# A change to a kernel

A Trainium2 kernel in Tile for eight cores. Each change is traced through the code before it is run; then its result is given, and at the end why.

## The inputs

From the reference program:

~~~python
kernel_name = 'mk_decoder_postln_d1_seqx_r8_92580d'
~~~

The reference program's inputs, by name, type and shape, before any split over the cores:

~~~text
x: bfloat16 [32, 56, 128]
ctx_1024: bfloat16 [32, 1500, 128]
L0_attn_w_qkv: bfloat16 [128, 384]
L0_attn_proj_matrix: bfloat16 [16, 8, 32]
L0_attn_w_out: bfloat16 [128, 128]
L0_attn_b_out: bfloat16 [128]
L0_xattn_Wq: bfloat16 [128, 128]
L0_xattn_bq: bfloat16 [128]
L0_xattn_Wk: bfloat16 [128, 128]
L0_xattn_bk: bfloat16 [128]
L0_xattn_Wv: bfloat16 [128, 128]
L0_xattn_bv: bfloat16 [128]
L0_xattn_Wo: bfloat16 [128, 128]
L0_xattn_bo: bfloat16 [128]
L0_ffn_W1: bfloat16 [128, 512]
L0_ffn_b1: bfloat16 [512]
L0_ffn_quantum_phases: bfloat16 [512]
L0_ffn_quantum_weights_real: bfloat16 [512]
L0_ffn_quantum_weights_imag: bfloat16 [512]
L0_ffn_W2: bfloat16 [512, 128]
L0_ffn_b2: bfloat16 [128]
~~~

## The kernel

This version passes the check below. Parts that the changes do not touch are left out, as marked.

~~~python
import contextlib
import numpy as np
import ml_dtypes
import concourse.bass as bass
from concourse import mybir
BF = mybir.dt.bfloat16
F32 = mybir.dt.float32
ACT = mybir.ActivationFunctionType
ALU = mybir.AluOpType
ENG = mybir.EngineType
NQ = 56
NB = 4
KC = 125
NC = 12
TP = 2
EPS = 1e-5
MAGIC = 12582912.0
TWO_PI = float(2.0 * np.pi)
SCALE = float(1.0 / np.sqrt(8.0))
def input_shard_spec():
    core = ("core_a", "core_b", "hbm")
    return {"x": (core, None, None), "ctx_1024": (core, None, None)}
def _constants():
# ... lines 24 to 26 left out
    pmask = (p // 8 == np.arange(16)[None]).astype(np.float32)
    hmask = (p % 64 // 8 == np.arange(8)[None]).astype(np.float32)
    eps = np.float32(1e-8)
    parts = []
# ... lines 31 to 35 left out
    zep[0:3] = np.array(parts)[:, None]
    return np.concatenate([ident, kvmask, pmask, zep, hmask], 1).astype(ml_dtypes.bfloat16)
def _selections():
    m = np.arange(64)
    sel = np.zeros((128, 4, 64))
    for s in range(2):
        mine = m[m // 8 % 2 == s]
        sel[32 * (mine // 16) + mine % 16, s, mine] = 1
        sel[32 * (mine // 16) + 16 + mine % 16, 2 + s, mine] = 1
    return sel.reshape(128, 256).astype(ml_dtypes.bfloat16)
def kernel(tc, ins, outs):
# ... lines 47 to 51 left out
    with contextlib.ExitStack() as es:
        one = es.enter_context(tc.tile_pool(name="one", bufs=1))
        wk = es.enter_context(tc.tile_pool(name="wk", bufs=3))
        pp = es.enter_context(tc.tile_pool(name="pp", bufs=5))
        ps_o = es.enter_context(tc.tile_pool(name="ps_o", bufs=1, space=bass.MemoryType.PSUM))
        ps_m = es.enter_context(tc.tile_pool(name="ps_m", bufs=3, space=bass.MemoryType.PSUM))
        head = es.enter_context(contextlib.ExitStack())
        ps_h = head.enter_context(tc.tile_pool(name="ps_h", bufs=4, space=bass.MemoryType.PSUM))
        es.enter_context(tc.manual_schedule(engines={ENG.PE, ENG.Activation, ENG.DVE, ENG.Pool, ENG.SP}))
        tiles = []
        def mtile(shape, dtype, tag, name):
            tiles.append(name)
            return ps_m.tile(shape, dtype, tag=tag, name=name)
        def mm(o, l, r, start=True, stop=True, **kw):
            return nc.tensor.matmul(o, l, r, start=start, stop=stop, skip_group_check=True, **kw)
        def mmc(o, l, r, start=True, stop=True):
            m = l.shape[-1]
            for j in range(0, m, 32):
                e = min(j + 32, m)
                mm(o[j:e], l[:, j:e], r, start, stop)
        def vcopy(o, i):
            return nc.vector.tensor_copy(out=o, in_=i)
        def acopy(o, i):
            return nc.scalar.copy(out=o, in_=i)
        def flat(t):
            return t.rearrange("p a b -> p (a b)")
        xt = one.tile([128, 2, 128], BF, name="xt")
        nc.vector.memset(xt[:], 0.0)
        xv = x.rearrange("(a b) n d -> b n a d", b=2)
        csa = one.tile([128, 216], BF, name="csa")
        ident, kvmask, pmask = csa[:, 0:128], csa[:, 128:160], csa[:, 160:176]
        zep, hmask = csa[:, 176:208], csa[:, 208:216]
        wqkv = one.tile([128, 384], BF, name="wqkv")
        proj = one.tile([128, 32], BF, name="proj")
        wraw = one.tile([128, 4, 128], BF, name="wraw")
        wout = one.tile([128, 128], BF, name="wout")
        w1 = one.tile([128, 512], BF, name="w1")
        w2 = one.tile([128, 4, 128], BF, name="w2")
        rows = one.tile([32, 128], BF, name="rows")
        brow = one.tile([128, 3, 128], BF, name="brow")
        b1row = one.tile([128, 512], BF, name="b1row")
        nc.vector.memset(rows[:], 0.0)
        nc.vector.memset(brow[:], 0.0)
        KEY = [0, 0, 0, 4]
        cT = [one.tile([128, 1504], BF, name=f"cT{b}") for b in range(NB)]
        kT = [one.tile([128, 1500], BF, name=f"kT{b}") for b in range(NB)]
        wT = one.tile([128, 4, 128], BF, name="wT")
        wvT, wqT, woT, wkT = (wT[:, i, :] for i in range(4))
        vv = [one.tile([128, NC, 8, 32], BF, name=f"vv{b}") for b in range(NB)]
        va = [one.tile([128, 4, 64], BF, name=f"va{b}") for b in range(NB)]
        def rows_of(b):
            return slice(64 * (b % 2), 64 * (b % 2) + NQ)
        crows = ctx.rearrange("b k d -> (b k) d")
        def load_ctx(b, lo, hi):
            r = 1500 * b - KEY[b]
            nc.sync.dma_start_transpose(out=cT[b][:, lo:hi], in_=crows[r + lo:r + hi])
        def load_w(e, i, n):
            e.dma_start(out=wraw[:, i, :], in_=ins["L0_xattn_" + n][:, :])
        nc.scalar.preload_act_table_set("natural_log_exp_and_others")
        nc.sync.dma_start(out=csa[:], in_=ca[:, :])
        nc.sync.dma_start(out=xt[0:NQ], in_=xv[0])
        nc.gpsimd.dma_start(out=xt[64:64 + NQ], in_=xv[1])
        nc.gpsimd.dma_start(out=proj[:], in_=ins["L0_attn_proj_matrix"].rearrange("h d f -> (h d) f"))
        nc.sync.dma_start(out=wqkv[:], in_=ins["L0_attn_w_qkv"][:, :])
        load_w(nc.gpsimd, 3, "Wk")
        load_w(nc.gpsimd, 0, "Wv")
        load_w(nc.gpsimd, 1, "Wq")
        nc.gpsimd.dma_start(out=brow[0:1, 0, :], in_=ins["L0_attn_b_out"][None, :])
        nc.gpsimd.dma_start(out=rows[0:1, :], in_=ins["L0_xattn_bq"][None, :])
        load_ctx(0, 0, 752)
        load_ctx(0, 752, 1504)
        nc.sync.dma_start(out=wout[:], in_=ins["L0_attn_w_out"][:, :])
        nc.sync.dma_start(out=rows[1:2, :], in_=ins["L0_xattn_bv"][None, :])
        for i, n in enumerate(("quantum_phases", "quantum_weights_real", "quantum_weights_imag")):
            nc.sync.dma_start(out=rows[4 + 4 * i:8 + 4 * i, :], in_=ins["L0_ffn_" + n].rearrange("(c p) -> c p", p=128))
        load_ctx(1, 0, 1504)
        load_w(nc.sync, 2, "Wo")
        load_ctx(2, 0, 1504)
        load_ctx(3, 0, 1504)
        nc.sync.dma_start(out=brow[0:1, 1, :], in_=ins["L0_xattn_bo"][None, :])
        nc.sync.dma_start(out=brow[0:1, 2, :], in_=ins["L0_ffn_b2"][None, :])
        for b in range(4):
            nc.gpsimd.memset(vv[b][:, :, :, 16:32], 1.0)
        for b in (2, 3):
            nc.gpsimd.memset(va[b][:], 0.0)
            nc.gpsimd.memset(va[b][rows_of(b), :, 32:64], 1.0)
        nc.gpsimd.memset(b1row[:], 0.0)
        mhalf = one.tile([128, 1], F32, name="mhalf")
        nc.vector.memset(mhalf[:], -0.5)
        magic = one.tile([128, 1], F32, name="magic")
        nc.vector.memset(magic[:], MAGIC)
        epsc = one.tile([128, 1], F32, name="epsc")
        nc.vector.memset(epsc[:], EPS)
        ones = one.tile([128, 128], BF, name="ones")
        nc.vector.memset(ones[:], 1.0)
        for b in range(2):
            nc.vector.memset(va[b][:], 0.0)
            nc.vector.memset(va[b][rows_of(b), :, 32:64], 1.0)
        x1b = one.tile([128, 2, 128], BF, name="x1b")
        x2b = one.tile([128, 2, 128], BF, name="x2b")
        x2T = one.tile([128, 2, 128], BF, name="x2T")
        frac = one.tile([128, 2, 4, 128], F32, name="frac")
        ob = one.tile([128, 2, 128], BF, name="ob")
        mine = one.tile([128, 128], BF, name="mine")
        mine2 = one.tile([NQ, 128], BF, name="mine2")
        last = one.tile([NQ, 128], BF, name="last")
        got, got1, got2 = (one.tile([NQ // TP, 8, TP * 128], BF, name=f"got{b}") for b in range(3))
        hello = one.tile([NQ // TP, 8, TP * 2], BF, name="hello")
        gotl = one.tile([NQ // TP, 8, TP * 128], BF, name="gotl")
        nc.vector.memset(x1b[:], 0.0)
        pbd = one.tile([128, 16, 32], BF, name="pbd")
        vecs = one.tile([128, 32], F32, name="vecs")
        hmf, bqm = (one.tile([128, 8], F32, name=n) for n in ("hmf", "bqm"))
        qbd = [one.tile([128, 8, NQ], BF, name=f"qbd{b}") for b in range(NB)]
        ste = [one.tile([128, 9], F32, name=f"ste{i}") for i in range(4)]
        def rstd_eps(mv, sl):
            rs = wk.tile([128, 1], F32, tag="rs", name="rse")
            nc.gpsimd.tensor_tensor(out=rs[sl], in0=mv[sl, 1:2], in1=mhalf[sl], op=ALU.pow)
            return rs
        def rstd_of(mv, sl, on_act, name):
            rs = wk.tile([128, 1], F32, tag="rs", name="rs" + name)
            if on_act:
                nc.scalar.activation(out=rs[sl], in_=mv[sl, 1:2], func=ACT.Ln, bias=epsc[sl])
                nc.scalar.activation(out=rs[sl], in_=rs[sl], func=ACT.Exp, scale=-0.5)
            else:
                nc.gpsimd.tensor_scalar(out=rs[sl], in0=mv[sl, 1:2], scalar1=EPS, scalar2=None, op0=ALU.add)
                nc.gpsimd.tensor_tensor(out=rs[sl], in0=rs[sl], in1=mhalf[sl], op=ALU.pow)
            return rs
        def stats(r, sl, name):
            st = wk.tile([128, 6], F32, tag="st", name="st" + name)
            mv = wk.tile([128, 2], F32, tag="mv", name="mv" + name)
            nc.vector.bn_stats(out=st[sl], in_=r)
            nc.vector.bn_aggr(out=mv[sl], in_=st[sl])
            return mv
        def normed(o, py, sl, mv, rs):
            return nc.vector.tensor_scalar(out=o, in0=py, scalar1=mv[sl, 0:1], scalar2=rs[sl], op0=ALU.subtract, op1=ALU.mult)
        def transpose(o, i, col):
            k, m = i.shape[0], i.shape[-1]
            idn = ident[0:k, 0:k] if k == 128 or i.base_partition() == 0 else ident[64:64 + k, 64:64 + k]
            if not col:
                return nc.tensor.transpose(o, i, idn)
            for j in range(0, m, 32):
                e = min(j + 32, m)
                nc.tensor.transpose(o[j:e], i[:, j:e], idn)
        qf = [one.tile([128, 4, 128], BF, name=f"qf{a}") for a in range(2)]
        kfs = [None, None]
        def features(a, first):
            t_ = (lambda o, i: nc.tensor.transpose(o, i, ident)) if first else (lambda o, i: transpose(o, i, True))
            m_ = mm if first else mmc
            tile, tag = (ps_h.tile, "h") if first else (mtile, "m")
            px = tile([128, 128], BF, tag=tag, name="px")
            t_(px[:], xt[:, a, :])
            xT = wk.tile([128, 128], BF, tag="xT", name="xT")
            vcopy(xT[:], px[:])
            yield 70, 150, 0
            pq = tile([128, 2, 128], F32, tag=tag, name="pq")
            m_(pq[:, 0, :], wqkv[:, 128:256], xT[:])
            m_(pq[:, 1, :], wqkv[:, 0:128], xT[:])
            pv = tile([128, 128], F32, tag=tag, name="pv")
            m_(pv[:], xT[:], wqkv[:, 256:384])
            kqT = wk.tile([128, 2, 128], BF, tag="kqT", name="kqT")
            cp = acopy if first else vcopy
            cp(kqT[:], pq[:])
            for b in (2 * a, 2 * a + 1):
                s = rows_of(b)
                cp(va[b][s, :, 0:32], pv[s].rearrange("p (c j) -> p c j", c=4))
            yield 200, 750, 0
            ke = wk.tile([128, 512], BF, tag="ke", name="ke")
            kr = wk.tile([128, 512], BF, tag="kr", name="kr")
            qe = wk.tile([128, 4, 128], BF, tag="qe", name="qe")
            if first:
                pk = [ps_h.tile([128, 256], F32, tag="h", name="pk") for i in range(2)]
                for i in range(2):
                    mm(pk[i][:], kqT[:, 0, :], flat(pbd[:, 8 * i:8 * i + 8, :]))
            else:
                pk = tile([128, 512], F32, tag=tag, name="pk")
                m_(pk[:], kqT[:, 0, :], flat(pbd[:]))
                nc.scalar.activation(out=ke[:], in_=pk[:], func=ACT.Exp)
                yield 260, 0, 1500
                nc.vector.tensor_scalar(out=ke[:], in0=ke[:], scalar1=1.0, scalar2=None, op0=ALU.min)
                nc.vector.scalar_tensor_tensor(out=kr[:], in0=pk[:], scalar=1.0, in1=ke[:], op0=ALU.add, op1=ALU.max)
            pf = tile([128, 4, 128], F32, tag=tag, name="pf")
            for c in range(4):
                m_(pf[:, c, :], flat(pbd[:, 4 * c:4 * c + 4, :]), kqT[:, 1, :])
            if first:
                for i in range(2):
                    ci = slice(256 * i, 256 * i + 256)
                    nc.scalar.activation(out=ke[:, ci], in_=pk[i][:], func=ACT.Exp)
                    nc.vector.tensor_scalar(out=kr[:, ci], in0=pk[i][:], scalar1=0.0, scalar2=None, op0=ALU.max)
                nc.vector.tensor_scalar(out=ke[:], in0=ke[:], scalar1=1.0, scalar2=None, op0=ALU.min)
            ws = (slice(0, 64), slice(64, 128)) if first else (slice(0, 128),)
            for w in ws:
                nc.scalar.activation(out=qe[:, :, w], in_=pf[:, :, w], func=ACT.Exp)
            kfs[a] = (ke, kr) if first else (kr,)
            yield 270, 950, 600
            for w in ws:
                nc.vector.tensor_scalar(out=qe[:, :, w], in0=qe[:, :, w], scalar1=1.0, scalar2=None, op0=ALU.min)
                nc.vector.scalar_tensor_tensor(out=qf[a][:, :, w], in0=pf[:, :, w], scalar=1.0, in1=qe[:, :, w],
                                               op0=ALU.add, op1=ALU.max)
                yield 0, 950, 0
        def attend(b, first):
            a, h, sl = b // 2, 64 * (b % 2), rows_of(b)
            w = sl
            tile, tag = (ps_h.tile, "h") if first else (mtile, "m")
            m_ = mm if first else mmc
            pkv = tile([128, 8, 32], F32, tag=tag, name="pkv")
            for c in range(4):
                for i, f in enumerate(kfs[a]):
                    m_(flat(pkv[:, 2 * c:2 * c + 2, :]), f[:, 128 * c:128 * c + 128], va[b][:, c, :],
                       i == 0 and (not first or c == 0), i == len(kfs[a]) - 1)
            km = wk.tile([128, 8, 32], BF, tag="kvm", name="kvm")
            nc.vector.tensor_tensor(out=km[:], in0=pkv[:], in1=kvmask.unsqueeze(1).broadcast_to([128, 8, 32]),
                                    op=ALU.mult)
            yield 140, 340, 0
            pa = tile([128, 2, NQ], F32, tag=tag, name="pa")
            for c in range(4):
                mm(pa[32 * c:32 * c + 32, 1, :], zep, ones[:, 0:NQ], True, False)
            for t in (1, 0):
                for c in range(4):
                    mm(pa[32 * c:32 * c + 32, t, :], km[:, 2 * c + t, :], qf[a][:, c, w], False, True)
            zr = wk.tile([128, NQ], F32, tag="zr", name="zr")
            nc.vector.reciprocal(out=zr[:], in_=pa[:, 1, :])
            aT = wk.tile([128, NQ], BF, tag="aT", name="aT")
            nc.vector.tensor_tensor(out=aT[:], in0=pa[:, 0, :], in1=zr[:], op=ALU.mult)
            if first:
                py = tile([128, 128], F32, tag=tag, name="py")
                m_(py[sl], ones[:, 0:NQ], brow[:, 0, :], True, False)
                m_(py[sl], ident[:, sl], xt[:, a, :], False, False)
            yield 110, 680, 0
            if not first:
                py = tile([128, 128], F32, tag=tag, name="py")
                m_(py[sl], ones[:, 0:NQ], brow[:, 0, :], True, False)
                m_(py[sl], ident[:, sl], xt[:, a, :], False, False)
            m_(py[sl], aT[:], wout[:], False, True)
            mv = stats(py[sl], sl, "a")
            rs = rstd_of(mv, sl, first, "a")
            x1T = wk.tile([128, NQ], BF, tag="x1T", name="x1T")
            if first:
                yc = wk.tile([128, 128], BF, tag="yc", name="yca")
                dg = wk.tile([128, NQ], BF, tag="dg", name="dga")
                nc.vector.tensor_scalar(out=yc[sl], in0=py[sl], scalar1=mv[sl, 0:1], scalar2=None, op0=ALU.subtract)
                nc.vector.tensor_scalar(out=dg[sl], in0=ident[sl, sl], scalar1=rs[sl], scalar2=None, op0=ALU.mult)
                yield
                pt = tile([128, NQ], F32, tag=tag, name="pt")
                mm(pt[:], yc[sl], dg[sl])
                vcopy(x1T[:], pt[:])
                yield
                pq = [tile([128, NQ], F32, tag=tag, name=f"pq{i}") for i in range(2)]
                for i in (1, 0):
                    mm(pq[i][:], wqT, x1T[:])
                nc.vector.scalar_tensor_tensor(out=qbd[b][:, 0:5], in0=pq[0][:].unsqueeze(1).broadcast_to([128, 5, NQ]), scalar=vecs[:, 0:1],
                                               in1=hmask[:, 0:5].unsqueeze(2).broadcast_to([128, 5, NQ]), op0=ALU.add, op1=ALU.mult)
                for j in range(5, 8):
                    nc.scalar.activation(out=qbd[b][:, j], in_=pq[1][:], func=ACT.Identity, scale=hmf[:, j:j + 1], bias=bqm[:, j:j + 1])
                normed(x1b[sl, a, :], py[sl], sl, mv, rs)
                yield
                return
            yield 210, 400, 850
            normed(x1b[sl, a, :], py[sl], sl, mv, rs)
            yield 0, 320, 0
            pt = tile([128, 128], BF, tag=tag, name="pt")
            transpose(pt[:], x1b[:, a, :], True)
            vcopy(x1T[:], pt[:, sl])
            yield
            pq = tile([128, NQ], F32, tag=tag, name="pq")
            m_(pq[:], wqT, x1T[:])
            nc.vector.scalar_tensor_tensor(out=qbd[b][:], in0=pq[:].unsqueeze(1).broadcast_to([128, 8, NQ]), scalar=vecs[:, 0:1],
                                           in1=hmask.unsqueeze(2).broadcast_to([128, 8, NQ]), op0=ALU.add, op1=ALU.mult)
            yield
        def context(b, c):
            return cT[b][:, KEY[b] + KC * c:KEY[b] + KC * c + KC]
        def score(o, b, u, k, q, start=True, stop=True):
            h = slice(64 * u, 64 * u + 64)
            return mm(o, kT[b][h, k], flat(qbd[b][h, q]), start, stop)
        def keys(b, first):
            for g in range(3):
                p = (ps_h.tile if first else mtile)([128, 500], F32, tag="h" if first else "m", name="pk")
                (mm if first else mmc)(p[:], wkT, cT[b][:, KEY[b] + 500 * g:KEY[b] + 500 * g + 500])
                (acopy if first else vcopy)(kT[b][:, 500 * g:500 * g + 500], p[:])
                yield
        def values(b, first):
            for g in range(3):
                p = mtile([128, 4, 128], F32, tag="m", name="pvv")
                for c in range(4):
                    (mm if first else mmc)(p[:KC, c, :], context(b, 4 * g + c), wvT)
                (acopy if first else vcopy)(vv[b][:KC, 4 * g:4 * g + 4, :, 0:16],
                                            p[:KC].rearrange("k c (g d) -> k c g d", d=16))
                yield 270, 600, 0
        turnb = one.tile([128, 4, NQ], F32, name="turnb")
        recs = one.tile([128, 48 + NQ], F32, name="recs")
        nc.gpsimd.memset(recs[:], 1.0)
        cl = one.tile([128, 48 + NQ], F32, name="cl")
        good = one.tile([128, 48 + NQ], BF, name="good")
        def clip(w):
            nc.vector.tensor_scalar(out=cl[:, w], in0=recs[:, w], scalar1=1e25, scalar2=1e-25, op0=ALU.min, op1=ALU.max)
        def compare(w):
            nc.vector.tensor_tensor(out=good[:, w], in0=cl[:, w], in1=recs[:, w], op=ALU.is_equal)
        def after(b, po):
            a, h, sl = b // 2, 64 * (b % 2), rows_of(b)
            oc = wk.tile([128, 4, NQ], BF, tag="oc", name="oc")
            vcopy(flat(oc[:]), po)
            yield 0, 350, 0
            pot = mtile([128, 4, 4, 32], BF, tag="m", name="pot")
            for i in range(4):
                transpose(pot[sl, 2 * (i % 2) + i // 2].rearrange("p a b -> p (a b)"), oc[:, i, :], True)
# ... lines 357 to 359 left out
            for s in range(2):
                nc.vector.tensor_tensor(out=o5[:, :, :, s, :], in0=pot[sl, 2 * s:2 * s + 2, :, 8 * s:8 * s + 8],
                                        in1=rec[sl, 2 * s:2 * s + 2].unsqueeze(3).broadcast_to([NQ, 2, 4, 8]), op=ALU.mult)
            yield 270, 700, 0
            pt = mtile([128, 128], BF, tag="m", name="pto")
            transpose(pt[:], ob[:, a, :], True)
            oT = wk.tile([128, NQ], BF, tag="oT", name="oT")
            nc.vector.tensor_scalar(out=oT[:], in0=pt[:, sl], scalar1=vecs[:, 1:2], scalar2=None, op0=ALU.add)
            yield 70, 200, 0
            py = mtile([128, 128], F32, tag="m", name="pyx")
            m_ = mmc
            m_(py[sl], ones[:, 0:NQ], brow[:, 1, :], True, False)
            m_(py[sl], ident[:, sl], x1b[:, a, :], False, False)
            m_(py[sl], oT[:], woT, False, True)
# ... lines 374 to 377 left out
            yield 0, 320, 0
            pt = mtile([128, 128], BF, tag="m", name="ptx")
            transpose(pt[:], x2b[:, a, :], True)
            vcopy(x2T[:, a, sl], pt[:, sl])
            yield 70, 100, 0
            ph = mtile([128, 4, NQ], F32, tag="m", name="ph")
            for c in range(4):
                cs = slice(128 * c, 128 * c + 128)
                m_(ph[:, c, :], w1[:, cs], x2T[:, a, sl], True, True)
            t = wk.tile([128, 4, NQ], F32, tag="t", name="t")
            n = wk.tile([128, 4, NQ], F32, tag="n", name="n")
            e = nc.gpsimd
            nc.vector.scalar_tensor_tensor(out=t[:], in0=ph[:], scalar=0.1 / TWO_PI, in1=turnb[:], op0=ALU.mult, op1=ALU.add)
            e.tensor_scalar(out=n[:], in0=t[:], scalar1=MAGIC, scalar2=MAGIC, op0=ALU.add, op1=ALU.subtract)
            e.tensor_tensor(out=frac[:, a, :, sl], in0=t[:], in1=n[:], op=ALU.subtract)
            if b == 2:
# ... lines 394 to 396 left out
        def after_last(b, po):
            a, sl = b // 2, rows_of(b)
            oc = [wk.tile([128, 2, NQ], BF, tag=f"oc{r}", name=f"oc{r}") for r in range(2)]
            pv = po.rearrange("p (r s n) -> p r s n", r=2, s=2)
            vcopy(oc[0][:], pv[:, 0])
            vcopy(oc[1][:], pv[:, 1])
            py = ps_t.tile([128, 128], F32, tag="t", name="pyx")
            mm(py[sl], ones[:, 0:NQ], brow[:, 1, :], True, False)
            mm(py[sl], bvb[:], woT, False, False)
            mm(py[sl], ident[:, sl], x1b[:, a, :], False, False)
            yield
            pn = mtile([128, 2, NQ], F32, tag="m", name="pn")
            for r in range(2):
                for t in (1, 0):
# ... lines 411 to 415 left out
            oT = wk.tile([128, NQ], BF, tag="oT", name="oT")
            nc.vector.tensor_tensor(out=oT[:], in0=pn[:, 0, :], in1=rec, op=ALU.mult)
            yield
            mm(py[sl], oT[:], woT, False, True)
            nc.vector.bn_stats(out=ste[3][sl, 0:6], in_=py[sl])
            yield
            mv = wk.tile([128, 2], F32, tag="mv", name="mvx")
# ... lines 423 to 425 left out
            ph = [mtile([128, 2, NQ], F32, tag="m", name="ph0"), ps_o.tile([128, 512], F32, tag="o", name="ph1")[:, 0:2 * NQ].rearrange("p (c n) -> p c n", c=2)]
            for k in range(2):
                for i in range(2):
                    mm(ph[k][:], ident, turns[:, i, 2 * k:2 * k + 2].unsqueeze(2).broadcast_to([128, 2, NQ]), i == 0, False)
            yield
            yc = wk.tile([128, 128], BF, tag="yc", name="yc")
            dg = wk.tile([128, NQ], BF, tag="dg", name="dg")
            nc.vector.tensor_scalar(out=yc[sl], in0=py[sl], scalar1=mv[sl, 0:1], scalar2=None, op0=ALU.subtract)
            nc.vector.tensor_scalar(out=dg[sl], in0=ident[sl, sl], scalar1=rs[sl], scalar2=None, op0=ALU.mult)
            yield
            pt = mtile([128, NQ], F32, tag="m", name="ptx")
            mm(pt[:], yc[sl], dg[sl])
            vcopy(x2T[:, a, sl], pt[:])
            yield
            for c in range(4):
                mm(ph[c // 2][:, c % 2, :], w1s[:, 128 * c:128 * c + 128], x2T[:, a, sl], False, True)
            yield
            n = [wk.tile([128, 2, NQ], F32, tag=f"n{k}", name=f"n{k}") for k in range(2)]
            nc.vector.tensor_scalar(out=n[0][:], in0=ph[0][:], scalar1=MAGIC, scalar2=None, op0=ALU.add)
            nc.scalar.activation(out=n[1][:], in_=ph[1][:], func=ACT.Identity, bias=magic[:])
            nc.scalar.activation(out=x2b[sl, a, :], in_=yc[sl], func=ACT.Copy, scale=rs[sl])
            yield
            for k in range(2):
# ... lines 449 to 451 left out
        fl = one.tile([1, 1], mybir.dt.int32, name="fl")
        def count():
            clip(slice(48, 48 + NQ))
            yield
            compare(slice(48, 48 + NQ))
            yield
            pc = mtile([128, 48 + NQ], F32, tag="m", name="pc")
            mm(pc[0:1, :], ones[:, 0:1], good[:])
            yield
            nc.vector.tensor_reduce(out=fl[:], in_=pc[0:1, :], axis=mybir.AxisListType.X, op=ALU.min)
            yield
        pbm = one.tile([128, 896], BF, name="pbm")
        ocm = one.tile([128, 4, NQ], BF, name="ocm")
        mx = one.tile([112, 8, 3], F32, name="mx")
        mxs = one.tile([112, 8], F32, name="mxs")
        mxb = one.tile([112, 16], BF, name="mxb")
        hsel = one.tile([16, 8], BF, name="hsel")
        recm = one.tile([128, 4, 4], F32, name="recm")
        neg = one.tile([16, KC], BF, name="neg")
        bd = one.tile([16, 8, 112], BF, name="bd")
        oTm = one.tile([128, NQ], BF, name="oTm")
        stm = one.tile([128, 6], F32, name="stm")
        mvm = one.tile([128, 2], F32, name="mvm")
        rsm = one.tile([128, 1], F32, name="rsm")
        tm, nm = (one.tile([128, 4, NQ], F32, name=n) for n in ("tm", "nm"))
        def with_max():
            p0, p1, p2 = ps = [ps_t.tile([128, 512], F32, tag="t", name="pmx") for _ in range(3)]
            v, s, p, order = nc.vector, nc.scalar, nc.tensor, tc.alloc_semaphore("order")
            X = mybir.AxisListType.X
            used = [p0, p1, p2, pbm, ocm, mx, mxs, mxb, hsel, neg, bd, oTm, stm, mvm, rsm, tm, nm, csa, wT, w1, vecs, recm, ones,
                    brow, turnb, epsc, x1b, x2b, x2T, ob, frac] + qbd + kT + vv
            stages = []
            def on(e, *work):
                stages.append((e, work))
            def rowmax(b, h):
                hs = slice(64 * (h // 4), 64 * (h // 4) + 64)
                on(p, *[lambda g=g: mm(ps[g][:112, 0:500], flat(qbd[b][hs, 2 * (h % 4):2 * (h % 4) + 2]),
                                       kT[b][hs, 500 * g:500 * g + 500]) for g in range(3)])
                on(v, *[lambda g=g: v.tensor_reduce(out=mx[:, h, g:g + 1], in_=ps[g][:112, 0:500], axis=X, op=ALU.max)
                        for g in range(3)])
            def chunk_scores(b, c):
                for u in range(2):
                    score(ps[u][:KC, 0:448], b, u, slice(KC * c, KC * c + KC), slice(0, 8), True, False)
                    i = mm(ps[u][:KC, 0:448], neg[:], flat(bd[:, 4 * u:4 * u + 4]), False, True)
                return i
            def chunk(b, c):
                on(p, lambda: chunk_scores(b, c))
                on(s, *[lambda u=u: s.activation(out=pbm[:KC, 448 * u:448 * u + 448], in_=ps[u][:KC, 0:448], func=ACT.Exp, scale=SCALE)
                        for u in range(2)])
                on(p, lambda: products_av(b, c, p2, pbm))
            def row(b):
# ... lines 503 to 505 left out
                on(v, lambda: v.tensor_reduce(out=mxs[:], in_=mx[:], axis=X, op=ALU.max))
                on(v, lambda: vcopy(mxb[:, 0:8], mxs[:]))
                on(v, lambda: v.tensor_tensor(out=mxs[:], in0=mxs[:], in1=mxb[:, 0:8], op=ALU.subtract))
                on(v, lambda: vcopy(mxb[:, 8:16], mxs[:]))
                on(p, lambda: mm(p0[0:16, 0:112], mxb[:], ident[0:112, 0:112]))
                on(v, lambda: v.tensor_tensor(out=bd[:], in0=p0[0:16, 0:112].unsqueeze(1).broadcast_to([16, 8, 112]),
                                              in1=hsel.unsqueeze(2).broadcast_to([16, 8, 112]), op=ALU.mult))
                for c in range(NC):
                    chunk(b, c)
                on(v, lambda: vcopy(flat(ocm[:]), p2[:, 0:224]))
                pot = p0[:].rearrange("p (k j d) -> p k j d", k=4, j=4)
                at = [128 * (2 * (i % 2) + i // 2) for i in range(4)]
# ... lines 518 to 520 left out
                on(v, *[lambda i=i: v.tensor_tensor(out=o5[:, :, :, i, :], in0=pot[sl, 2 * i:2 * i + 2, :, 8 * i:8 * i + 8],
                                                    in1=recm[sl, 2 * i:2 * i + 2].unsqueeze(3).broadcast_to([NQ, 2, 4, 8]),
                                                    op=ALU.mult) for i in range(2)])
                on(p, lambda: mm(p1[:, 0:NQ], ob[sl, a, :], ident[sl, sl]))
                on(v, lambda: v.tensor_scalar(out=oTm[:], in0=p1[:, 0:NQ], scalar1=vecs[:, 1:2], scalar2=None, op0=ALU.add))
                on(p, lambda: mm(p0[sl, 0:128], ones[:, 0:NQ], brow[:, 1, :], True, False),
                   lambda: mm(p0[sl, 0:128], ident[:, sl], x1b[:, a, :], False, False),
                   lambda: mm(p0[sl, 0:128], oTm[:], woT, False, True))
                on(v, lambda: v.bn_stats(out=stm[sl], in_=p0[sl, 0:128]))
                on(v, lambda: v.bn_aggr(out=mvm[sl], in_=stm[sl]))
                on(s, lambda: s.activation(out=rsm[sl], in_=mvm[sl, 1:2], func=ACT.Ln, bias=epsc[sl]))
                on(s, lambda: s.activation(out=rsm[sl], in_=rsm[sl], func=ACT.Exp, scale=-0.5))
                on(v, lambda: normed(x2b[sl, a, :], p0[sl, 0:128], sl, mvm, rsm))
                on(p, lambda: mm(p1[:, 0:NQ], x2b[sl, a, :], ident[sl, sl]))
                on(v, lambda: vcopy(x2T[:, a, sl], p1[:, 0:NQ]))
                ph = p0[:, 0:4 * NQ].rearrange("p (c n) -> p c n", c=4)
                for c in range(4):
                    cs = slice(128 * c, 128 * c + 128)
                    on(p, lambda c=c, cs=cs: mm(ph[:, c, :], w1[:, cs], x2T[:, a, sl], True, True))
                on(v, lambda: v.scalar_tensor_tensor(out=tm[:], in0=ph, scalar=0.1 / TWO_PI, in1=turnb[:], op0=ALU.mult, op1=ALU.add))
                on(v, lambda: v.tensor_scalar(out=nm[:], in0=tm[:], scalar1=MAGIC, scalar2=MAGIC, op0=ALU.add, op1=ALU.subtract))
                on(v, lambda: v.tensor_tensor(out=frac[:, a, :, sl], in0=tm[:], in1=nm[:], op=ALU.subtract))
            on(v, lambda: v.memset(neg[:], -1.0))
            on(v, lambda: v.tensor_tensor(out=hsel[:], in0=ident[0:16, 0:8], in1=ident[0:16, 8:16], op=ALU.add))
            for b in range(NB):
                row(b)
            with tc.tile_critical(name="with_max", done={(order, len(stages)): used}):
                for k, (e, work) in enumerate(stages):
                    if k:
                        e.wait_ge(order, k)
# ... lines 551 to 553 left out
        turn = one.tile([128, 4], F32, name="turn")
        tmp = one.tile([128, 4], F32, name="tmp")
        sc = one.tile([128, 2, 4], F32, name="sc")
        wrs, wis = (one.tile([128, 4], F32, name=n) for n in ("wrs", "wis"))
        turns = one.tile([128, 2, 4], BF, name="turns")
        b1c = one.tile([128, 4], F32, name="b1c")
        sel = one.tile([128, 4, 64], BF, name="sel")
        w1s = one.tile([128, 512], BF, name="w1s")
        bvb = one.tile([128, NQ], BF, name="bvb")
        def phases():
            p = nc.gpsimd
            p.tensor_scalar(out=turn[:], in0=vecs[:, 4:8], scalar1=1.0 / TWO_PI, scalar2=None, op0=ALU.mult)
            p.tensor_scalar(out=tmp[:], in0=turn[:], scalar1=MAGIC, scalar2=MAGIC, op0=ALU.add, op1=ALU.subtract)
            p.tensor_tensor(out=sc[:, 0, :], in0=turn[:], in1=tmp[:], op=ALU.subtract)
            p.tensor_scalar(out=sc[:, 1, :], in0=sc[:, 0, :], scalar1=0.25, scalar2=None, op0=ALU.add)
            p.tensor_scalar(out=tmp[:], in0=sc[:, 1, :], scalar1=MAGIC, scalar2=MAGIC, op0=ALU.add, op1=ALU.subtract)
            p.tensor_tensor(out=sc[:, 1, :], in0=sc[:, 1, :], in1=tmp[:], op=ALU.subtract)
            p.tensor_scalar(out=tmp[:], in0=vecs[:, 12:16], scalar1=0.1, scalar2=None, op0=ALU.mult)
            p.tensor_tensor(out=wrs[:], in0=vecs[:, 8:12], in1=tmp[:], op=ALU.mult)
            p.tensor_tensor(out=wis[:], in0=vecs[:, 12:16], in1=tmp[:], op=ALU.mult)
        def biased():
            pb1 = mtile([128, 4], F32, tag="m", name="pb1")
            mmc(pb1[0:32, 0:1], w2[:, 3, 0:32], ones[:, 0:1])
            for c in range(4):
                mmc(pb1[:, c:c + 1], b1row[:, 128 * c:128 * c + 128], ones[:, 0:1])
            vcopy(b1c[:], pb1[:])
            nc.vector.tensor_scalar(out=w1s[:], in0=w1[:], scalar1=0.1 / TWO_PI, scalar2=None, op0=ALU.mult)
            vcopy(bvb[:], vecs[:, 1:2].broadcast_to([128, NQ]))
            p = nc.gpsimd
            p.tensor_scalar(out=b1c[:], in0=b1c[:], scalar1=0.1 / TWO_PI, scalar2=None, op0=ALU.mult)
            p.tensor_tensor(out=turn[:], in0=sc[:, 0, :], in1=b1c[:], op=ALU.add)
            p.tensor_copy(out=turnb[:], in_=turn[:].unsqueeze(2).broadcast_to([128, 4, NQ]))
            p.tensor_copy(out=turns[:, 0, :], in_=turn[:])
            p.tensor_tensor(out=turn[:], in0=turn[:], in1=turns[:, 0, :], op=ALU.subtract)
            p.tensor_copy(out=turns[:, 1, :], in_=turn[:])
            yield
        def load_vecs():
            pv = mtile([128, 32], BF, tag="m", name="pvec")
            nc.tensor.transpose(pv[:], rows[:], ident[0:32, 0:32])
            vcopy(vecs[:], pv[:])
            vcopy(hmf[:], hmask)
            nc.vector.tensor_scalar(out=bqm[:], in0=hmask, scalar1=vecs[:, 0:1], scalar2=None, op0=ALU.mult)
        junk = ps_o.tile([128, 512], F32, tag="o", name="junk")
        def warm(n):
            for _ in range(n):
                mm(junk[:, 0:64], ones[:], ones[:, 0:64])
        f0, s0, s1 = features(0, True), attend(0, True), attend(1, False)
        v0, k0 = values(0, True), keys(0, True)
        warm(40)
        next(f0)
        for i in range(2):
            hs = slice(8 * i, 8 * i + 8)
            nc.vector.tensor_tensor(
                out=pbd[:, hs], in0=proj[:].unsqueeze(1).broadcast_to([128, 8, 32]),
                in1=pmask[:, hs].unsqueeze(2).broadcast_to([128, 8, 32]), op=ALU.mult)
        warm(9)
        next(f0)
        warm(9)
        next(f0)
        for i, j in ((3, 4), (0, 2)):
            pw = mtile([128, 2, 128], BF, tag="m", name="pw")
            for k in range(i, j):
                nc.tensor.transpose(pw[:, k - i, :], wraw[:, k, :], ident)
            acopy(wT[:, i:j], pw[:, 0:j - i])
        next(f0)
        next(s0)
        next(k0)
        next(k0)
        next(s0)
        next(f0)
        next(k0)
        next(v0)
        load_vecs()
        next(s0)
        next(v0)
        next(v0)
        warm(12)
        next(s0)
        warm(8)
        next(s0)
        pw = mtile([128, 128], BF, tag="m", name="pwo")
        nc.tensor.transpose(pw[:], wraw[:, 2, :], ident)
        vcopy(woT, pw[:])
        phases()
        head.close()
        main = es.enter_context(contextlib.ExitStack())
        ps_s = main.enter_context(tc.tile_pool(name="ps_s", bufs=2, space=bass.MemoryType.PSUM, reuse_waits="tile"))
        AV_, S_, E_ = 223, 310, 800
        FEATURES = [(70, 150, 0, 1), (200, 750, 0, 2), (260, 0, 0, 1, 478), (270, 800, 0, 1, 478), (0, 820, 0, 0)]
        ATTEND = [(140, 340, 0, 1), (110, 680, 0, 1), (210, 400, 900, 1), (0, 320, 0, 0), (70, 100, 0, 1), (30, 560, 0, 1)]
        KEYS = [(260, 585, 0, 1)] * 3
        VALUES = [(270, 600, 0, 1)] * 3
        AFTER = [(0, 350, 0, 0), (270, 700, 0, 1), (70, 200, 0, 1), (210, 400, 900, 1), (0, 320, 0, 0), (70, 100, 0, 1),
                 (130, 320, 0, 1)]
        side = []
        clock = {"pe": 0, "dve": 0, "act": 0, "start": 0}
        free = [0, 0, 0]
        FAR = 10 ** 9
        def add(g, costs, dls, ready=0):
            side.append({"g": g, "c": list(costs), "d": list(dls), "t": ready, "held": []})
        def begin(e):
            t = max(clock["pe"], e["t"])
            n = e["c"][0][3]
            return max(t, sorted(free)[n - 1]) if n else t
# ... lines 658 to 683 left out
        def step():
            clock["start"] = max(clock["act"], clock["pe"] + 190)
            clock["act"] = clock["start"] + E_
            clock["pe"] += AV_
            while True:
                end = max(clock["act"], clock["start"] + E_) - 190 - S_ + 40
                able = [e for e in side if begin(e) + e["c"][0][0] <= end]
                if not able:
                    break
                part(min(able, key=lambda e: e["d"][0]))
        def scores(prev):
            clock["pe"] = max(clock["pe"], prev + 60) + S_
        def finish(i):
            while True:
                due = [e for e in side if e["d"][0] <= i]
                if not due:
                    break
                part(min(due, key=lambda e: begin(e)))
        def by(last, n, gap=1.0):
            return [last - gap * (n - 1 - i) for i in range(n)]
        def both(f, *more):
            yield from f
            for m in more:
                add(*m, clock["dve"])
        def clears():
            for t in (ob, x2b):
# ... lines 710 to 720 left out
            yield
        nc.sync.dma_start(out=b1row[0:1, :], in_=ins["L0_ffn_b1"][None, :])
        nc.sync.dma_start(out=w1[:], in_=ins["L0_ffn_W1"][:, :])
        nc.sync.dma_start(out=w2[:], in_=ins["L0_ffn_W2"].rearrange("(c p) d -> p c d", p=128))
        nc.gpsimd.dma_start(out=flat(sel[:]), in_=cb[:, :])
        add(s1, ATTEND, by(11, 6))
        add(keys(1, False), KEYS, (10, 14, 18))
        add(biased(), [(20, 500, 0, 1)], (21,), 12000)
        add(values(1, False), VALUES, (13, 17, 21))
        add(clears(), [(0, 300, 0, 0)] * 3, (11, 12, 20))
        add(both(features(1, False), (attend(2, False), ATTEND, by(22, 6, 1.3)), (attend(3, False), ATTEND, by(34, 6, 1.5))),
            FEATURES, by(12, 5))
        for b in (2, 3):
            add(values(b, False), VALUES, [12 * b + k for k in (1, 5, 9)])
            add(keys(b, False), KEYS, [12 * b + k for k in (-2, 2, 6)])
        pend = []
        cur = [None]
        def products_av(b, c, po, pt_):
            for r in range(2):
                for j in range(4):
                    g = 4 * r + j
                    i = mm(po[32 * j:32 * j + 32, 112 * r:112 * r + 112], vv[b][:KC, c, g, :], pt_[:KC, 112 * g:112 * g + 112],
                       c == 0 and r == 0, c == NC - 1)
            return i
        def flush():
            b, c, pt_ = pend.pop(0)
            if c == 0:
                cur[0] = ps_o.tile([128, 512], F32, tag="o", name=f"po{b}")
            po = cur[0][:, 0:224]
            products_av(b, c, po, pt_)
            if b == NB - 1 and c > 2:
                mm(cur[0][0:32, 384:512], ones[:, 0:32], ones[:], False, True)
            if c == NC - 1 and b < NB - 1:
                g = after(b, po)
                add(g, AFTER, by(12 * b + 26, 7, 1.5), clock["pe"] + 190)
        for b in range(NB):
            for c in range(NC):
                finish(12 * b + c)
                s = ps_s.tile([128, 2, 512], F32, tag="s", name="s")
                pb = pp.tile([128, 896], BF, tag="p", name="p")
# ... lines 761 to 763 left out
                nc.scalar.activation(out=pb[:KC].rearrange("p (u k) -> p u k", u=2), in_=s[:KC, :, 0:448],
                                     func=ACT.Exp, scale=SCALE)
                pend.append((b, c, pb))
                if len(pend) > 2:
# ... lines 768 to 774 left out
        ps_t = es.enter_context(tc.tile_pool(name="ps_t", bufs=4, space=bass.MemoryType.PSUM, reuse_waits="tile"))
        sn = one.tile([128, 2, 4], F32, name="sn")
        av = one.tile([128, 4], F32, name="av")
        dA = one.tile([128, 4, 128], BF, name="dA")
        sb = one.tile([128, 2, 4, 128], BF, name="sb")
        def sines(a, w, c=slice(0, 4), scale=TWO_PI):
            nc.scalar.activation(out=sb[:, a, c, w], in_=frac[:, a, c, w], func=ACT.Sin, scale=scale)
        def ffn(a, w, o, st, tile, tag, parts):
            n = w.stop - w.start
            sl = slice(0, n)
            k = 4 // parts
            pz = [ps_t.tile([128, k, n], F32, tag="t", name="pz") for _ in range(parts)]
            for c in range(4):
                cs = slice(128 * c, 128 * c + 128)
                mm(pz[c // k][:, c % k, :], b1row[:, cs], ones[:, 0:n], c % k == 0, False)
                mm(pz[c // k][:, c % k, :], w1[:, cs], x2T[:, a, w], False, False)
            yield
            ab = wk.tile([128, 4, 128], BF, tag="ab", name="ab")
# ... lines 793 to 805 left out
            mv = wk.tile([128, 2], F32, tag="mv", name="mve")
# ... lines 807 to 813 left out
        def broadcast(k, o, i):
            return cc.remote_dma_broadcast_einops(o, i, remote_sem=cc.sems[k], repeat="R (q t) f -> S q R (t f)", sizes={"t": TP})
        ov = out.rearrange("(r a b) (q t) d -> b a q r (t d)", a=2, b=2, t=TP)
        pace = one.tile([1, 1], F32, name="pace")
        def store(e, b, i):
            e.dma_start(out=ov[b % 2, b // 2], in_=i)
# ... lines 820 to 824 left out
        def forwards(tile, tag):
            return (ffn(0, w0, mine[:], ste[0], tile, tag, 2), ffn(1, w2_, mine2[:], ste[1], ps_t.tile, "t", 1),
                    ffn(1, w3, last[:], ste[2], tile, tag, 2))
        def amplitude(c):
            if c == 3:
                return nc.vector.tensor_scalar(out=dA[:, c, :], in0=ident, scalar1=av[:, c:c + 1], scalar2=None, op0=ALU.mult)
            return nc.scalar.activation(out=dA[:, c, :], in_=ident, func=ACT.Copy, scale=av[:, c:c + 1])
        g3, (f0, f2, f3), cn = after_last(3, cur[0][:, 0:224]), forwards(mtile, "m"), count()
# ... lines 833 to 907 left out
~~~

## The check

Each version is built for the chip and then run in the instruction-level simulator with its race detector on. The run must end, and the outputs must be finite and agree with the reference within bounds. A version can fail by a data race, a semaphore race, a deadlock, NaN or inf, wrong values, a read of memory that it has not written, or a refusal by the build. The simulator fills memory that was never written with NaN and refuses most reads of bytes that still belong to an earlier tile. Tile gives a tile its slot at its first write; tiles of one tag take their slots in the order in which the code first writes them, while other ready work may be reordered; a deadlock over slots is found when the kernel is built.

## Change 1, to the kernel above

~~~diff
--- before.py
+++ after.py
@@ -110,7 +110,7 @@
         nc.scalar.preload_act_table_set("natural_log_exp_and_others")
         nc.sync.dma_start(out=csa[:], in_=ca[:, :])
         nc.sync.dma_start(out=xt[0:NQ], in_=xv[0])
-        nc.gpsimd.dma_start(out=xt[64:64 + NQ], in_=xv[1])
+        nc.sync.dma_start(out=xt[64:64 + NQ], in_=xv[1])
         nc.gpsimd.dma_start(out=proj[:], in_=ins["L0_attn_proj_matrix"].rearrange("h d f -> (h d) f"))
         nc.sync.dma_start(out=wqkv[:], in_=ins["L0_attn_w_qkv"][:, :])
         load_w(nc.gpsimd, 3, "Wk")
@@ -161,7 +161,7 @@
         nc.vector.memset(x1b[:], 0.0)
         pbd = one.tile([128, 16, 32], BF, name="pbd")
         vecs = one.tile([128, 32], F32, name="vecs")
-        hmf, bqm = (one.tile([128, 8], F32, name=n) for n in ("hmf", "bqm"))
+        hmf = one.tile([128, 8], F32, name="hmf")
         qbd = [one.tile([128, 8, NQ], BF, name=f"qbd{b}") for b in range(NB)]
         ste = [one.tile([128, 9], F32, name=f"ste{i}") for i in range(4)]
         def rstd_eps(mv, sl):
@@ -244,7 +244,9 @@
                 nc.scalar.activation(out=qe[:, :, w], in_=pf[:, :, w], func=ACT.Exp)
             kfs[a] = (ke, kr) if first else (kr,)
             yield 270, 950, 600
-            for w in ws:
+            for k, w in enumerate(ws):
+                if k:
+                    vcopy(hmf[:], hmask)
                 nc.vector.tensor_scalar(out=qe[:, :, w], in0=qe[:, :, w], scalar1=1.0, scalar2=None, op0=ALU.min)
                 nc.vector.scalar_tensor_tensor(out=qf[a][:, :, w], in0=pf[:, :, w], scalar=1.0, in1=qe[:, :, w],
                                                op0=ALU.add, op1=ALU.max)
@@ -290,19 +292,22 @@
                 yc = wk.tile([128, 128], BF, tag="yc", name="yca")
                 dg = wk.tile([128, NQ], BF, tag="dg", name="dga")
                 nc.vector.tensor_scalar(out=yc[sl], in0=py[sl], scalar1=mv[sl, 0:1], scalar2=None, op0=ALU.subtract)
+                yield
                 nc.vector.tensor_scalar(out=dg[sl], in0=ident[sl, sl], scalar1=rs[sl], scalar2=None, op0=ALU.mult)
-                yield
-                pt = tile([128, NQ], F32, tag=tag, name="pt")
+                pq = [tile([128, NQ], F32, tag=tag, name=f"pq{i}") for i in range(2)]
+                for i in (1, 0):
+                    mm(pq[i][:], rows[0:1, :], ones[0:1, 0:NQ], True, False)
+                pt = mtile([128, NQ], F32, tag="m", name="pt")
                 mm(pt[:], yc[sl], dg[sl])
                 vcopy(x1T[:], pt[:])
                 yield
-                pq = [tile([128, NQ], F32, tag=tag, name=f"pq{i}") for i in range(2)]
                 for i in (1, 0):
-                    mm(pq[i][:], wqT, x1T[:])
-                nc.vector.scalar_tensor_tensor(out=qbd[b][:, 0:5], in0=pq[0][:].unsqueeze(1).broadcast_to([128, 5, NQ]), scalar=vecs[:, 0:1],
-                                               in1=hmask[:, 0:5].unsqueeze(2).broadcast_to([128, 5, NQ]), op0=ALU.add, op1=ALU.mult)
-                for j in range(5, 8):
-                    nc.scalar.activation(out=qbd[b][:, j], in_=pq[1][:], func=ACT.Identity, scale=hmf[:, j:j + 1], bias=bqm[:, j:j + 1])
+                    mm(pq[i][:], wqT, x1T[:], False, True)
+                nc.vector.tensor_tensor(out=qbd[b][:, 0:6], in0=pq[0][:].unsqueeze(1).broadcast_to([128, 6, NQ]),
+                                        in1=hmask[:, 0:6].unsqueeze(2).broadcast_to([128, 6, NQ]), op=ALU.mult)
+                for j in (6, 7):
+                    nc.scalar.activation(out=qbd[b][:, j], in_=pq[1][:], func=ACT.Copy, scale=hmf[:, j:j + 1])
+                yield
                 normed(x1b[sl, a, :], py[sl], sl, mv, rs)
                 yield
                 return
@@ -591,8 +596,6 @@
             pv = mtile([128, 32], BF, tag="m", name="pvec")
             nc.tensor.transpose(pv[:], rows[:], ident[0:32, 0:32])
             vcopy(vecs[:], pv[:])
-            vcopy(hmf[:], hmask)
-            nc.vector.tensor_scalar(out=bqm[:], in0=hmask, scalar1=vecs[:, 0:1], scalar2=None, op0=ALU.mult)
         junk = ps_o.tile([128, 512], F32, tag="o", name="junk")
         def warm(n):
             for _ in range(n):
@@ -620,19 +623,20 @@
         next(k0)
         next(k0)
         next(s0)
-        next(f0)
+        next(v0)
+        next(s0)
         next(k0)
-        next(v0)
-        load_vecs()
-        next(s0)
         next(v0)
         next(v0)
         warm(12)
         next(s0)
         warm(8)
         next(s0)
+        next(f0)
         pw = mtile([128, 128], BF, tag="m", name="pwo")
         nc.tensor.transpose(pw[:], wraw[:, 2, :], ident)
+        load_vecs()
+        next(s0)
         vcopy(woT, pw[:])
         phases()
         head.close()
~~~

### Trace

1. The hunks in order.
 - The `xt[64:64 + NQ]` load moves from the Pool queue to the SP queue, with the same bytes.
 - `bqm` is dropped; `hmf` stays a `[128, 8]` F32 tile in pool `one`.
 - In `features`, the loop over `ws` becomes `enumerate(ws)`, with `vcopy(hmf[:], hmask)` when `k` is non-zero.
 - In `attend` with `first`, a `yield` now stands before `dg`. Both `pq` tiles (tag "h") open with a bias matmul from `rows[0:1, :]`, and `pt` moves to tag "m". The query write splits 6/2, ACT uses `Copy` with scale `hmf`, and a `yield` precedes `normed`.
 - `load_vecs` loses its writes of `hmf` and `bqm`.
 - At top level, the last `next(f0)` and `load_vecs()` move later, `next(v0)` moves earlier, and there is one more `next(s0)`.

2. The `xt` load. The tile is cleared by `nc.vector.memset(xt[:], 0.0)` before both loads, and its reader is the transpose in the first `next(f0)`. Both loads are plain HWDGE copies to disjoint partitions 0..55 and 64..119. Tile orders the memset, the loads and the transpose, because all of them go through the one tile `xt`. Closed.

3. Does anything still read `bqm`? The only printed reader was `bias=bqm[:, j:j + 1]`, which is replaced, and the only writer was in `load_vecs`, which is removed. No printed use remains.

4. Do the generator counts still match? Yields of `attend(0, True)` in the new code are:
 - 1, after `km`;
 - 2, after the `py` start (`yield 110, 680, 0`);
 - 3, after `yc`;
 - 4, after `vcopy(x1T[:], pt[:])`;
 - 5, after the `qbd` writes;
 - 6, after `normed`.

 The calls of `next(s0)` are one after the fourth `next(f0)`, one after two `next(k0)`, the added one after `next(v0)`, one after `warm(12)`, one after `warm(8)`, and one after `load_vecs()`. Six meet six, so no StopIteration occurs. `v0` and `k0` are still advanced three times each, for three groups.

5. Trips of `features(0, True)`. The yields are `70, 150, 0`, then `200, 750, 0`. The `260` yield lies in the `else` arm and is skipped. Then come `270, 950, 600` and one `0, 950, 0` per window, where `ws` is (0:64, 64:128).
 - Calls 1 to 3 reach the `270` yield.
 - Call 4, just after the `pw` loop, runs `k = 0`: no `hmf` copy, `qf[0][:, :, 0:64]` written.
 - Call 5 runs `k = 1`: `vcopy(hmf[:], hmask)`, then the window 64:128.

 In the new top level, call 5 is the `next(f0)` placed after `warm(8)` and its `next(s0)`.

6. Does `attend(0)` need the half of `qf[0]` that is now late? It reads `qf[0][:, c, w]` with `w = slice(0, 56)`, inside the first window. `attend(1)`, which reads 64:120, is added to `side` after `head.close()`, later than call 5. This suspicion is void.

7. Slots of tag "h", four in all. `pf` now stays live until call 5 of `f0`.
 - First writes from there run: `pf`, `pkv`, two `pk`, `pa`, `py`, the third `pk`, `pq1`, `pq0`.
 - `pkv` is released by `km`, each `pk` by its `acopy`, and `pa` by the reciprocal and the `aT` product.
 - At `pq0` the live tiles are `pf`, `py`, `pq1` and `pq0`, which is four of four.

 Could fixed rotation put `pa` on the slot of `pf`? With px=0, pq=1, pv=2, pk=3, pk=0 and pf=1, it would give pkv=2, pk=3, pk=0 and pa=1. The old code too wrote and read `pa` on the in-order Vector stream before the last reader of `pf`, and it builds, so slots come from whichever is free. Moving `pt` to tag "m" is what keeps the count at four. No cycle shows.

8. Tag "m", three slots: `pvv`, `pt`, `pvv`, `pwo` and `pvec` each have one copy out that is issued beside their writers. `pwo` and `pvec` are live together, which is two. No cycle shows here.

9. The new bias matmul. `rows[0:1, :]` and `ones[0:1, 0:NQ]` both start at partition 0, K = 1, M = 128, N = 56, so the output covers `pq[i]`. `rows[0:1]` is written by the DMA of `L0_xattn_bq`. The start flag clears that tile's bank over all four quadrants, and the later `mm(pq[i][:], wqT, x1T[:], False, True)` adds. The Trainium skill states that a `first_mm` matmul clears bits over the bank and written quadrants, and that later ones accumulate. The two `pq` tiles are in different banks, as PSUM tiles are padded to one bank. The value is bias plus projection, times the mask, as before.

10. The query write. Vector covers slots 0..5 with `hmask[:, 0:6]`, one PSUM input and one SBUF input. ACT covers 6 and 7 with `scale=hmf[:, j:j + 1]`, a `[128, 1]` pointer operand. Together all eight slots of `qbd[b]` are written. The operands are legal; the contents of `hmf` are the remaining question.

11. Who writes `hmf` before that ACT read? The old writer, `vcopy(hmf[:], hmask)` in `load_vecs`, is gone, and no memset of `hmf` is printed. The only printed writer is in call 5 of `f0` (step 5). The read is in call 5 of `s0` (step 4), which the text places directly after `warm(8)`. The added `next(f0)` is the next line. So the code issues

 `nc.scalar.activation(out=qbd[b][:, j], in_=pq[1][:], func=ACT.Copy, scale=hmf[:, j:j + 1])`

 before any write of `hmf`. Tile's tracking makes the later copy a write after that read, so it is ordered behind the read, not ahead. Reordering of ready work cannot turn the order around.

12. Could call 4 have written it? There `k` is 0 and `if k:` is false. Could `features(1, False)` have done so? Its `ws` has a single window, so `k` never reaches 1, and it runs later in any case. `features` cannot add an earlier write on the evidence printed, as its printed body covers the whole path.

13. `load_vecs()` moved later: the first reads of `vecs` are now in `phases()`, after it, since the first attend no longer reads `vecs`. `mv`, `rs` and `py` stay live to `normed` in call 6, with few tiles of tags "rs" and "mv" between. Nothing fails there.

14. Weighing. The read of `hmf` ahead of its only write holds on every schedule: the scale operand is memory never written, as pool `one` holds nothing earlier under that name. It would be met at the first query of batch 0, before any NaN from it could reach an output. Slots, matmul flags and counts all close. The forecast is a failure by an unwritten read, with a NaN report or a build refusal as less likely labels for the same fault.

Verdict before the run: it reads memory that it has not written, or goes out of bounds (chance of passing: 4 in 100).

### Result

The version read memory that it had not written, or went out of bounds.

~~~text
concourse.bass_interp.WorkerFailure: Worker process crashed during simulation: 1 (exit code 1), 2 (exit code 1), 3 (exit code 1), 4 (exit code 1), 5 (exit code 1), 6 (exit code 1), 7 (exit code 1), 8 (exit code 1)
Worker 1 raised RuntimeError: Attempt to read data for sbuf tensor hmf_206 (id: 53) accessed memory that's uninitialized
(The other workers' errors are in this exception's `raised`, and on stderr.)
~~~

## Trying a fix

Step 11 found it: `hmf_206` in the message is the tile `hmf`, read as `scale=hmf[:, j:j + 1]` before its only copy. A repair must put that copy earlier; at `k == 0` it precedes the query and leaves the second window deferred.

~~~diff
--- before.py
+++ after.py
@@ -246,5 +246,5 @@
             yield 270, 950, 600
             for k, w in enumerate(ws):
-                if k:
+                if first and not k:
                     vcopy(hmf[:], hmask)
                 nc.vector.tensor_scalar(out=qe[:, :, w], in0=qe[:, :, w], scalar1=1.0, scalar2=None, op0=ALU.min)
~~~

The fourth `next(f0)` now writes all of `hmf` from `csa`, before any call of `s0`, and Tile makes the scalar read wait for it. No tile, slot or yield is added, and `features(1, False)` skips the copy. The remaining risk is a fault behind the first: the opened `pq` groups, the late release of `pf` under tag "h", or a slip in left-out lines. The counts recounted in steps 4, 7 and 8 make that unlikely. Chance of passing: 91 in 100.

The patched version passed the check.

The pass confirms that the copy at `k == 0` cures the fault: the fourth `next(f0)` now writes `hmf` ahead of every call of `s0`. The patched version was not run on a chip. Given up is the copy's place between the two windows; the second window stays deferred. Moving the fifth `next(f0)` ahead of the fifth `next(s0)` would also mend the order, but would give up part of that deferral. No other hunk was tested alone.

## Why change 1 failed

The deciding rule is the check's own: memory never written may as a rule not be read as an activation's scale operand. Tile's tracking follows program order, so a write that comes later in the code cannot serve an earlier read. In the kernel before change 1 the copy stood in `load_vecs()`, called before the third `next(s0)`, while the read stood in the fifth.

A chip could be harmed too: by the code, the scale would be whatever SBUF held, so slots 6 and 7 of `qbd[0]` could be wrong (not run).

The trace in hindsight. Steps 5 and 11 decided it. The recounts of yields, six for `s0` and five for `f0`, hold.

Step 7 says "The old code too wrote and read `pa` on the in-order Vector stream before the last reader of `pf`". Its order is right: in the old code `pa` was handled in the second `next(s0)`, ahead of the fifth `next(f0)`. The slip is the engine, since matmuls write `pa` and Vector only reads it. `py` too was opened in that second call; the third `pk`, `pt` and the `pq` tiles came after `pf` was done.

Step 2 calls the transpose in the first `next(f0)` the reader of `xt`, but it is only the first one: `features(1, False)` and the `py` matmuls of `attend` read the tile too. Tile orders those reads behind the loads as well, so its conclusion stands.

Step 8 is false in two details. All three `pvv` tiles come before `pt`, not one of them after it, and the copy out of `pwo` stands after `load_vecs()` and a `next(s0)`, not beside its writer.

The patched version leaves the PSUM slots as in change 1 and passed, which settles the doubts of steps 7 and 8 over slot cycles. The matmul flags of step 9 pass as well.

To carry over. When generator steps are reordered, or a tile's write is moved into one of them, count which `next` runs the write and which `next` first reads the tile. The write must come first in the code.
